# A change to a kernel

A Trainium2 kernel in raw Bass. Each change is traced through the code before it is run; then its result is given, and at the end why.

## The inputs

From the reference program:

~~~python
kernel_name = 'mk_adj_resnorm_d4_adj_r2_343e44'
~~~

The reference program's inputs, by name, type and shape:

~~~text
x: float32 [32, 256, 384]
adj: bool [32, 256, 256]
L0_gnn_W: float32 [12, 384, 32]
L0_gnn_b: float32 [32]
L0_gnn_w_src: float32 [12, 32, 1]
L0_gnn_w_dst: float32 [12, 32, 1]
L0_gnn_H_w: float32 [384, 384]
L0_gnn_H_b: float32 [384]
L1_gnn_Wq: float32 [384, 384]
L1_gnn_bq: float32 [384]
L1_gnn_Wk: float32 [384, 384]
L1_gnn_bk: float32 [384]
L1_gnn_Wv: float32 [384, 384]
L1_gnn_bv: float32 [384]
L1_gnn_Wf: float32 [384, 384]
L1_gnn_bf: float32 [384]
L2_gnn_W: float32 [12, 384, 32]
L2_gnn_b: float32 [32]
L2_gnn_w_src: float32 [12, 32, 1]
L2_gnn_w_dst: float32 [12, 32, 1]
L2_gnn_H_w: float32 [384, 384]
L2_gnn_H_b: float32 [384]
L3_gnn_W: float32 [12, 384, 32]
L3_gnn_b: float32 [32]
L3_gnn_w_src: float32 [12, 32, 1]
L3_gnn_w_dst: float32 [12, 32, 1]
L3_gnn_H_w: float32 [384, 384]
L3_gnn_H_b: float32 [384]
~~~

## The kernel

This version passes the check below. Parts that the changes do not touch are left out, as marked.

~~~python
import concourse.bass as bass
from concourse import mybir
from contextlib import ExitStack
P = 128
WSCALE = 64.0
EPS = 1e-5
NEG = 9.0e15
class Graph:
    def __init__(self, pairs, layer, half, parity):
        self.pairs, self.layer, self.half, self.p = pairs, layer, half, parity
        self.s = half * 2 + parity
    def moved(self, halves, parity):
# ... lines 13 to 20 left out
    def prev(self):
        return self.moved(0, 0) if self.p == 1 else self.moved(-1, 1)
    def before(self):
        return self.moved(-1, self.p)
# ... lines 25 to 30 left out
class Signal:
    def __init__(self, sem, graphs, layers, per=1):
        self.sem, self.graphs, self.layers, self.per = sem, graphs, layers, per
    def at(self, graph, k=None):
        base = sum(self.per * self.graphs for layer in self.layers if layer < graph.layer)
        if graph.layer not in self.layers:
            return base
        value = graph.s * self.per + (base + (self.per if k is None else k))
        return max(value, 0) if isinstance(value, int) else value
# ... lines 40 to 44 left out
    def at(self, graph):
        if graph.layer < 0:
            return 0
        return graph.half * 16 + (graph.layer * 16 * (self.graphs // 2) + 16)
def residual_graph_layers(nc, a, out):
    f32, f16, bf16, u8 = mybir.dt.float32, mybir.dt.float16, mybir.dt.bfloat16, mybir.dt.uint8
    ALU, ACT, AX = mybir.AluOpType, mybir.ActivationFunctionType, mybir.AxisListType
    B, N, C = a["x"].shape
    NT, KC = N // P, C // P
    HEADS = 12
# ... lines 55 to 58 left out
    DH = C // MH
    DV = DH + 1
    LAYERS, ATT = 4, 1
    GATS = tuple(layer for layer in range(LAYERS) if layer != ATT)
    NW = 4
# ... lines 64 to 69 left out
    with ctx:
        def sb(name, shape, dt=f32):
            return ctx.enter_context(nc.sbuf_tensor(name, shape, dt))
        def sem(name):
            return ctx.enter_context(nc.semaphore(name))
# ... lines 75 to 77 left out
        mask = sb("mask", [P, 2, NT, N], u8)
        x_hi = sb("x_hi", [P, 2, KC, N], f16)
        x_lo = sb("x_lo", [P, 2, KC, N], f16)
# ... lines 81 to 90 left out
        ones12 = sb("ones12", [HEADS, P])
        row_pq = sb("row_pq", [4, 4])
        row_in = sb("row_in", [4, C])
        row_hi = sb("row_hi", [4, C], f16)
        bias_row = sb("bias_row", [4, 2, C], f16)
        pick_row = sb("pick_row", [4, 2, P], f16)
        bias_col = sb("bias_col", [P, 2, KC])
        minus_half = sb("minus_half", [P, NT])
        wscale = sb("wscale", [P, NT, HEADS, 1])
        one = sb("one", [P, KC, 1])
        minus_one = sb("minus_one", [P, NT])
        eps_whole = sb("eps_whole", [P, NT])
        eps_half = sb("eps_half", [P, NT])
        sd = sb("sd", [P, NT, 2 * HEADS])
        d_max = sb("d_max", [HEADS, 1])
        d_max_diag = sb("d_max_diag", [HEADS, HEADS])
        s_pos = sb("s_pos", [HEADS, N])
# ... lines 108 to 113 stand in the diff
        neg_adj = sb("neg_adj", [P, 2, NT, N], f16)
        rden = sb("rden", [P, NT, HEADS])
        row_max = sb("row_max", [P, 2, NT])
        settled = sb("settled", [P, NT])
        stats = sb("stats", [P, NT, 6])
        mean_var = sb("mean_var", [P, NT, 2])
        var_eps = sb("var_eps", [P, NT])
        rstd = sb("rstd", [P, NT])
        mean_rstd = sb("mean_rstd", [P, NT])
        shift = sb("shift", [P, NT])
        h_sb = sb("h_sb", [P, NT, HEADS, EV])
        buf_a = sb("buf_a", [P, NW * NT * N // 2])
        buf_b = sb("buf_b", [P, 2, 2 * NT * HEADS * EV])
        buf_c = sb("buf_c", [P, 2 * NT * C])
        buf_d = sb("buf_d", [P, 2 * NT * C])
        buf_e = sb("buf_e", [P, NT * HEADS * EV])
        buf_f = sb("buf_f", [P, NT * C])
# ... lines 131 to 135 left out
        ps_t, ps_h, ps_b, ps_o = ps("ps_t"), ps("ps_h"), ps("ps_b"), ps("ps_o")
        t_flat = ps_t[:, :, :].rearrange("p t c -> p (t c)")
        tr_ps = t_flat[:, 0:KC * N].rearrange("p (k n) -> p k n", k=KC)
# ... lines 139 to 171 left out
        def project(slot, hi, lo, layer, tile=None, bias=None):
            for t in range(NT) if tile is None else (tile,):
                last = split_product(ps_h[:, t, 0:C], lambda k: hi[:, k, t * P:(t + 1) * P],
                                     lambda k: lo[:, k, t * P:(t + 1) * P], slot, bias is not None)
                if bias is not None:
                    last = add_bias(ps_h[:, t, 0:C], layer, bias)
# ... lines 178 to 196 left out
        def normalise_factors(graph, eps):
# ... lines 198 to 203 left out
            nc.gpsimd.tensor_tensor(mean_rstd[:, :], mean_var[:, :, 0], rstd[:, :], ALU.mult)\
                .then_inc(mr_ready.sem, 1)
            nc.gpsimd.wait_ge(mr_ready.sem, mr_ready.at(graph))
            nc.gpsimd.tensor_tensor(shift[:, :], mean_rstd[:, :], minus_one[:, :], ALU.mult)\
                .then_inc(shift_ready.sem, 1)
        def normalise_apply(graph):
            nc.scalar.wait_ge(shift_ready.sem, shift_ready.at(graph))
            nc.scalar.wait_ge(saved.of(graph), saved.at(graph.before()))
            for t in range(NT):
                nc.scalar.activation(x_out[:, graph.p, t, :], y[:, t, :], ACT.Identity, bias=shift[:, t:t + 1],
                                     scale=rstd[:, t:t + 1]).then_inc(normed.sem, 1)
        w_att = buf_a[:, :].bitcast(f16).rearrange("p (i t n) -> p i t n", i=NW, t=NT)
# ... lines 216 to 228 left out
        sT_ps = t_flat[0:HEADS, N:2 * N]
        dT_ps = t_flat[0:HEADS, 2 * N:3 * N]
# ... lines 231 to 242 left out
        dmax_ps_ready = Signal(sem("dmax_ps_ready"), B, GATS)
        s_hi_ready = Signal(sem("s_hi_ready"), B, GATS)
        parts_ready = Signal(sem("parts_ready"), B, GATS)
        above_ready = Signal(sem("above_ready"), B, GATS)
        v_scaled = Signal(sem("v_scaled"), B, GATS)
        gv_scaled = Signal(sem("gv_scaled"), B, GATS)
        vals_hi = Signal(sem("vals_hi"), B, GATS)
        gvals_ready = Signal(sem("gvals_ready"), B, GATS)
        gvals_hi = Signal(sem("gvals_hi"), B, GATS)
        neg_adj_ready = Signal(sem("neg_adj_ready"), B, GATS)
        half_scaled = Signal(sem("half_scaled"), B, GATS, 2)
        half_read = Signal(sem("half_read"), B, GATS, 2)
        drel_ready = Signal(sem("drel_ready"), B, GATS)
        gd_ready = Signal(sem("gd_ready"), B, GATS)
        h_sb_ready = Signal(sem("h_sb_ready"), B, GATS)
        d64_ready = Signal(sem("d64_ready"), B, GATS)
        vals_ready = Signal(sem("vals_ready"), B, GATS)
        gate_ps_ready = Signal(sem("gate_ps_ready"), B, GATS, NT)
# ... lines 261 to 267 stand in the diff
        zexp_ready = Signal(sem("zexp_ready"), B, GATS)
        zpos_ready = Signal(sem("zpos_ready"), B, GATS)
# ... lines 270 to 275 stand in the diff
                for q in range(2)]
        probsT = [buf_b[:, 1, V_WORDS:V_WORDS + NT * N].bitcast(f16).rearrange("p (r t q) -> p r t q", r=2, t=NT),
                  neg_adj[:, :, :, :]]
        qT = [buf_c[:, q * NT * C:(q + 1) * NT * C].bitcast(f16).rearrange("p (r k n) -> p r k n", r=2, k=KC)
              for q in range(2)]
        kT = [b.bitcast(f16).rearrange("p (r k n) -> p r k n", r=2, k=KC)
              for b in (h_sb[:, :, :, :].rearrange("p t h e -> p (t h e)")[:, 0:NT * C], buf_d[:, 0:NT * C])]
        att = buf_e[:, 0:NT * C].rearrange("p (t h e) -> p t h e", t=NT, h=MH)
        att_flat = buf_e[:, 0:NT * C].rearrange("p (t c) -> p t c", t=NT)
        att_parts = buf_g[:, 0:NT * C].bitcast(f16).rearrange("p (i k n) -> p i k n", i=2, k=KC)
        att_hi, att_lo = att_parts[:, 0], att_parts[:, 1]
        neg_mask = [buf_f[:, 0:NT * N // 2].bitcast(bf16).rearrange("p (t k) -> p t k", t=NT),
                    buf_d[:, NT * C:NT * C + NT * N // 2].bitcast(bf16).rearrange("p (t k) -> p t k", t=NT)]
        qk_raw = buf_b[:, 0, V_WORDS:V_WORDS + KC * N].rearrange("p (k n) -> p k n", k=KC)
        qk_ps = ps_h[:, :, :].rearrange("p t c -> p (t c)")[:, 0:KC * N].rearrange("p (k n) -> p k n", k=KC)
        negm_ready = Signal(sem("negm_ready"), B, (ATT,))
        q_ps_ready = Signal(sem("q_ps_ready"), B, (ATT,))
        q_ready = Signal(sem("q_ready"), B, (ATT,))
# ... lines 294 to 322 left out
        def splits_until(layer, which):
            return order.index((layer, which)) + 1
        def load_weights(sp, layer, which):
            i = order.index((layer, which))
# ... lines 327 to 329 left out
        def split_weights_hi(act, layer, which):
            i = order.index((layer, which))
            act.wait_ge(w_loaded[i % 2], 16 * (i // 2 + 1))
            nc.scalar.activation(w_hi[:, slot_of[layer, which]], w_stage[:, i % 2], ACT.Copy, scale=WSCALE)\
                .then_inc(w_hi_ready, 1)
        def split_weights_lo(dve, layer, which):
            i = order.index((layer, which))
            dve.wait_ge(w_hi_ready, i + 1)
            nc.vector.scalar_tensor_tensor(w_lo[:, slot_of[layer, which]], w_stage[:, i % 2], WSCALE,
                                           w_hi[:, slot_of[layer, which]], op0=ALU.mult, op1=ALU.subtract)\
# ... lines 340 to 361 left out
        def prepare_rows(dve, layer):
# ... lines 363 to 367 left out
            chain(nc.vector.tensor_scalar(row_in[:, :], row_in[:, :], WSCALE, None, ALU.mult))
            chain(nc.vector.tensor_copy(row_hi[:, :], row_in[:, :]))
            chain(nc.vector.tensor_scalar(row_in[:, :], row_in[:, :], row_pq[:, 0:1], None, ALU.mult))
            chain(nc.vector.scalar_tensor_tensor(bias_row[:, layer % 2], row_hi[:, :], row_pq[:, 1:2],
                                                 row_in[:, :], op0=ALU.mult, op1=ALU.add))
            if layer == ATT:
                last = nc.vector.tensor_scalar(bias_col[:, 0, :], bias_col[:, 0, :], 1.0 / DH ** 0.5, None, ALU.mult)
            else:
                for i in range(2):
                    w = w_score[:, i, :].rearrange("p (k o) -> p k o", o=1).to_broadcast([P, KC, HEADS])
                    last = nc.vector.tensor_tensor(score_mat[:, layer % 2, :, i * HEADS:(i + 1) * HEADS],
                                                   head_of[:, :, :], w, ALU.mult)
# ... lines 380 to 384 left out
        def load_x(sp, g):
# ... lines 386 to 388 left out
            sp.wait_ge(xt_ready.sem, xt_ready.at(g.before()))
            src = x_dram[g.s] if g.layer == 0 else x_all[:, g.s]
            sp.dma_start(x_in[:, g.p], src).then_inc(x_loaded.of(g), 16)
        def load_res(sp, g):
            sp.wait_ge(y_ready.sem, y_ready.at(g.before()))
# ... lines 394 to 405 left out
        def is_gat(g):
            return g.layer in GATS
# ... lines 408 to 411 left out
        def pipeline(eng, layer, first, step, last):
# ... lines 413 to 416 left out
            with eng.Fori(2, B // 2 - 1) as i:
# ... lines 418 to 461 left out
        with nc.Block() as block:
            @block.sync
            def _(sp):
                def step(g):
# ... lines 466 to 469 left out
                    if exists(g.prev()):
                        store(sp, g.prev())
# ... lines 472 to 482 left out
                sp.wait_ge(saved.of(END.prev()), saved.at(END.prev()))
                sp.wait_ge(saved.of(END), saved.at(END))
            @block.tensor
            def _(pe):
# ... lines 487 to 489 left out
                def values(g, t):
                    if t == 0:
                        pe.wait_ge(lo_ready.sem, lo_ready.at(g))
                        pe.wait_ge(gate_t_ready.sem, gate_t_ready.at(g.prev()))
# ... lines 494 to 508 left out
                                                    score_mat[:, g.layer % 2, k, :], start=(k == 0), stop=(k == KC - 1))
                    last.then_inc(sd_ps_ready.sem, 1)
                def transpose_scores(g):
                    pe.wait_ge(sd_ready.sem, sd_ready.at(g))
                    for dst, c in ((sT_ps, 0), (dT_ps, HEADS)):
                        for t in range(NT):
                            last = nc.tensor.transpose(dst[:, t * P:(t + 1) * P], sd[:, t, c:c + HEADS], ident[:, :])
                    last.then_inc(sdt_ready.sem, 1)
                def broadcast_dmax(g):
                    pe.wait_ge(diag_ready.sem, diag_ready.at(g))
                    nc.tensor.matmul(dmax_ps, ones12[:, :], d_max_diag[:, :], start=True, stop=True)\
                        .then_inc(dmax_ps_ready.sem, 1)
                def gate(g, t):
                    if t == 0:
                        if g.begins_layer():
                            pe.wait_ge(w_lo_ready, splits_until(g.layer, H))
                        pe.wait_ge(h_sb_ready.sem, h_sb_ready.at(g))
                    project(slot_of[g.layer, H], x_hi[:, g.p], x_lo[:, g.p], g.layer, t, bias=1).then_inc(gate_ps_ready.sem, 1)
# ... lines 527 to 533 stand in the diff
                    last.then_inc(bcast_ready.sem, 1)
                def sum_neighbours(g, j):
                    if j == 0:
                        pe.wait_ge(vals_ready.sem, vals_ready.at(g))
                        pe.wait_ge(gvals_ready.sem, gvals_ready.at(g))
                        pe.wait_ge(neg_adj_ready.sem, neg_adj_ready.at(g))
                    if 2 * j % HALF == 0:
                        pe.wait_ge(half_read.sem, half_read.at(g, 2 * j // HALF))
                        heads = slice(2 * j, 2 * j + HALF)
                        for t in range(NT):
                            for m in range(NT):
                                for r in range(2):
                                    nc.tensor.matmul(sums[:, t, :, 1, :], neg_adj[:, g.p, m, t * P:(t + 1) * P],
# ... lines 547 to 553 stand in the diff
                                    last = nc.tensor.matmul(
                                        sums[:, t, h % HALF].rearrange("p r e -> p (r e)"),
                                        w_att[:, h % NW, m, t * P:(t + 1) * P], vals[g.p][:, r, m, h, :],
                                        start=False, stop=(m == NT - 1 and r == 1), skip_group_check=True)
                        last.then_inc(summed.sem, 1)
                def gat_step(g):
                    n, ahead = g.next(), g.next().next()
                    for j in range(PAIRS):
                        if exists(n):
                            if j < NT:
                                values(n, j)
                            elif j == 2:
                                transpose_th(n)
                            elif j == 3:
                                scores(n)
                            elif j == 5:
                                broadcast_dmax(n)
                                gate(n, 1)
                                broadcast_s(n, 0)
                                if exists(ahead):
                                    pe.wait_ge(drel_ready.sem, drel_ready.at(n))
# ... lines 575 to 599 left out
                def project_v(g):
                    project(slot_of[ATT, WV], x_hi[:, g.p], x_lo[:, g.p], g.layer, bias=0)\
                        .then_inc(v_ps_ready.sem, 1)
                def score(g, h):
# ... lines 604 to 609 left out
                    for t in range(NT):
                        dst = ps_b[:, h % 2, t * N:(t + 1) * N]
# ... lines 612 to 616 left out
                def transpose_probs(g, h):
                    pe.wait_ge(p_ready.sem, p_ready.at(g, h + 1))
                    for t in range(NT):
                        for k in range(NT):
                            last = nc.tensor.transpose(ps_b[:, h % 2, k * N + t * P:k * N + (t + 1) * P],
                                                       probs[:, h % 2, t, k * P:(k + 1) * P], ident[:, :])
                    last.then_inc(pt_ps_ready.sem, 1)
                def attend(g, h):
                    pe.wait_ge(pt_lo_ready.sem, pt_lo_ready.at(g, h + 1))
                    if h == 0:
                        pe.wait_ge(v_ready.sem, v_ready.at(g))
                        pe.wait_ge(att_ready.sem, att_ready.at(g.prev()))
# ... lines 629 to 639 left out
                def project_out(g, t):
                    if t == 0:
                        pe.wait_ge(attlo_ready.sem, attlo_ready.at(g))
                    project(slot_of[ATT, WF], att_hi, att_lo, g.layer, t, bias=1).then_inc(out_ready.sem, 1)
                def att_step(g):
                    n, b, ahead = g.next(), g.prev(), g.next().next()
                    for h in range(MH):
                        transpose_probs(g, h)
                        if h == 0:
                            pe.wait_ge(lo_ready.sem, lo_ready.at(n))
                            pe.wait_ge(y_ready.sem, y_ready.at(b.prev()))
# ... lines 651 to 671 left out
                def first(g):
# ... lines 673 to 681 left out
                    pe.wait_ge(drel_ready.sem, drel_ready.at(g))
# ... lines 683 to 709 left out
                def att_to_gat(g):
                    n, b, ahead = g.next(), g.prev(), g.next().next()
                    for h in range(MH):
                        transpose_probs(g, h)
                        if h == 0:
                            pe.wait_ge(y_ready.sem, y_ready.at(b.prev()))
# ... lines 716 to 737 left out
                    pe.wait_ge(drel_ready.sem, drel_ready.at(n))
                    transpose_att(g)
                    pe.wait_ge(pt_lo_ready.sem, pt_lo_ready.at(g))
                    broadcast_s(n, 0)
                    broadcast_s(n, 1)
                    pe.wait_ge(gate_t_ready.sem, gate_t_ready.at(n))
                    pe.wait_ge(attlo_ready.sem, attlo_ready.at(g))
                    transpose_x(ahead)
                    project_out(g, 0)
                    project_out(g, 1)
                    pe.wait_ge(y_ready.sem, y_ready.at(g))
                for layer in range(LAYERS):
                    if layer == ATT:
                        pipeline(pe, layer, att_step, att_step, att_to_gat)
                    else:
                        pipeline(pe, layer, first if layer == 0 else gat_step, gat_step,
                                 gat_to_att if layer + 1 == ATT else gat_step)
            @block.scalar
            def _(act):
                def load_mask(g):
# ... lines 758 to 764 stand in the diff
                    act.wait_ge(xt_ready.sem, xt_ready.at(g))
                    if is_att(g.before()):
                        act.wait_ge(k_ps_ready.sem, k_ps_ready.at(g.before()))
                        act.wait_ge(v_ps_ready.sem, v_ps_ready.at(g.before()))
                    else:
                        act.wait_ge(gate_ps_ready.sem, gate_ps_ready.at(g.before()))
                    nc.scalar.activation(x_hi[:, g.p], tr_ps, ACT.Copy).then_inc(hi_ready.sem, 1)
                def tanh_h(g):
                    act.wait_ge(h_ready.sem, h_ready.at(g))
                    nc.scalar.activation(th, ps_h[:, :, 0:C], ACT.Tanh, scale=1.0 / WSCALE).then_inc(th_ready.sem, 1)
                def keep_thT(g):
                    act.wait_ge(tht_ready.sem, tht_ready.at(g))
                    nc.scalar.activation(thT, tr_ps, ACT.Copy).then_inc(tht_sb_ready.sem, 1)
                def keep_h(g):
                    act.wait_ge(hb_ready.sem, hb_ready.at(g))
                    act.wait_ge(vals_ready.sem, vals_ready.at(g.prev()))
                    act.wait_ge(gvals_ready.sem, gvals_ready.at(g.prev()))
                    nc.scalar.activation(h_sb[:, :, :, 0:E], ps_h[:, :, 0:C].rearrange("p t (h e) -> p t h e", e=E), ACT.Copy)\
                        .then_inc(h_sb_ready.sem, 1)
                def exp_gd(g):
                    act.wait_ge(drel_ready.sem, drel_ready.at(g))
                    nc.scalar.activation(D[:, :, :], below[:, :, :], ACT.Exp, scale=-0.2)
                    nc.scalar.activation(G[:, :, :], below[:, :, :], ACT.Exp, scale=-0.8)
                    nc.scalar.activation(b_node[:, g.p], above[:, :, :], ACT.Exp, scale=-0.8).then_inc(gd_ready.sem, 1)
                def negate_adj(g):
                    act.wait_ge(mask_loaded.of(g), mask_loaded.at(g))
                    nc.scalar.activation(neg_adj[:, g.p], mask[:, g.p], ACT.Copy, scale=-1.0)\
                        .then_inc(neg_adj_ready.sem, 1)
                def keep_vals_hi(g):
                    act.wait_ge(v_scaled.sem, v_scaled.at(g))
                    nc.scalar.activation(vals[g.p][:, 0, :, :, 0:EV], h_sb[:, :, :, :], ACT.Copy)\
                        .then_inc(vals_hi.sem, 1)
                def keep_gvals_hi(g):
                    act.wait_ge(gv_scaled.sem, gv_scaled.at(g))
                    nc.scalar.activation(vals[g.p][:, 0, :, :, EV:2 * EV], gvals, ACT.Copy).then_inc(gvals_hi.sem, 1)
                def gate_tanh(g):
                    act.wait_ge(gate_ps_ready.sem, gate_ps_ready.at(g))
                    act.wait_ge(gated_ready.sem, gated_ready.at(g.before()))
                    nc.scalar.activation(gate4[:, g.p], ps_h[:, :, 0:C], ACT.Tanh, scale=0.5 / WSCALE)\
                        .then_inc(gate_t_ready.sem, 1)
                def gate_scale(g):
                    act.wait_ge(gate_t_ready.sem, gate_t_ready.at(g))
                    nc.scalar.activation(gate4[:, g.p], gate4[:, g.p], ACT.Copy, scale=0.25, bias=0.25)\
                        .then_inc(gate_ready.sem, 1)
                def exp_z(g):
# ... lines 810 to 819 stand in the diff
                        for which in (WV, WF) if g.layer + 1 == ATT else (W, H):
                            split_weights_hi(act, g.layer + 1, which)
                    if exists(n):
                        tanh_h(n)
# ... lines 824 to 829 stand in the diff
                    if exists(ahead):
                        split_hi(ahead)
                    if exists(n):
                        keep_vals_hi(n)
                        keep_gvals_hi(n)
                        gate_scale(n)
                    if exists(b):
                        normalise_apply(b)
                def keep_q(g):
                    act.wait_ge(q_ps_ready.sem, q_ps_ready.at(g))
                    act.wait_ge(k_split.sem, k_split.at(g.prev()))
                    for e in range(KC):
                        last = nc.scalar.activation(qk_raw[:, e, :], qk_ps[:, e, :], ACT.Identity,
                                                    bias=bias_col[:, 0, e:e + 1], scale=1.0 / (WSCALE * DH ** 0.5))
                    last.then_inc(q_ready.sem, 1)
                def keep_v_hi(g):
                    act.wait_ge(v_ps_ready.sem, v_ps_ready.at(g))
                    src = ps_h[:, :, 0:C].rearrange("p t (h e) -> p t h e", e=DH)
                    nc.scalar.activation(v_sb[g.p][:, 0, :, :, 0:DH], src, ACT.Copy, scale=1.0 / WSCALE)\
                        .then_inc(v_hi_ready.sem, 1)
                def exp_scores(g, h):
                    act.wait_ge(max_ready.sem, max_ready.at(g, h + 1))
                    act.wait_ge(pt_ps_ready.sem, pt_ps_ready.at(g, h - 1))
                    for t in range(NT):
                        last = nc.scalar.activation(probs[:, h % 2, t, :], ps_b[:, h % 2, t * N:(t + 1) * N],
                                                    ACT.Exp, bias=row_max[:, h % 2, t:t + 1])
                    last.then_inc(p_ready.sem, 1)
                def keep_probsT_hi(g, h):
                    act.wait_ge(pt_ps_ready.sem, pt_ps_ready.at(g, h + 1))
                    act.wait_ge(att_ps_ready.sem, att_ps_ready.at(g, h - 1))
                    nc.scalar.activation(probsT[h % 2][:, 0].rearrange("p t q -> p (t q)"), ps_b[:, h % 2, :],
                                         ACT.Copy).then_inc(pt_hi_ready.sem, 1)
                def att_split_hi(g):
                    act.wait_ge(attT_ready.sem, attT_ready.at(g))
                    act.wait_ge(out_ready.sem, out_ready.at(g.prev()))
                    nc.scalar.activation(att_hi[:, :, :], tr_ps, ACT.Copy).then_inc(atthi_ready.sem, 1)
                def att_step(g):
                    n, b, ahead = g.next(), g.prev(), g.next().next()
# ... lines 868 to 870 left out
                    if is_att(b):
                        normalise_apply(b.prev())
# ... lines 873 to 889 left out
                    keep_probsT_hi(g, 5)
                    exp_scores(n, 0)
                def first(g):
                    if g.layer == 0:
                        load_mask(g)
                        split_hi(g)
                        tanh_h(g)
                        keep_thT(g)
                        keep_h(g)
                        negate_adj(g)
                        exp_gd(g)
                        keep_vals_hi(g)
                        gate_tanh(g)
                        split_hi(g.next())
                        keep_gvals_hi(g)
                        gate_scale(g)
                    gat_step(g)
# ... lines 907 to 912 stand in the diff
                    split_weights_hi(act, ATT, WK)
# ... lines 914 to 919 stand in the diff
                    exp_scores(n, 0)
                def att_to_gat(g):
                    n, b, ahead = g.next(), g.prev(), g.next().next()
                    load_mask(n)
                    keep_probsT_hi(g, 0)
                    exp_scores(g, 1)
                    normalise_apply(b.prev())
                    keep_probsT_hi(g, 1)
                    exp_scores(g, 2)
                    att_split_hi(b)
                    act.wait_ge(attT_ready.sem, attT_ready.at(b))
                    tanh_h(n)
                    keep_probsT_hi(g, 2)
                    exp_scores(g, 3)
                    keep_thT(n)
                    keep_h(n)
                    keep_probsT_hi(g, 3)
# ... lines 937 to 959 left out
            def _(dve):
# ... lines 961 to 967 left out
                def max_targets(g):
# ... lines 969 to 973 left out
                    nc.vector.tensor_scalar(d_max_diag[:, :], ident[0:HEADS, 0:HEADS], d_max[:, 0:1], None, ALU.mult)\
                        .then_inc(diag_ready.sem, 1)
                def split_s(g):
                    part = lambda q: s_parts[32 * q:32 * q + HEADS, g.p, :]
                    dve.wait_ge(spos_ready.sem, spos_ready.at(g))
                    nc.vector.tensor_copy(part(0), s_pos[:, :]).then_inc(s_hi_ready.sem, 1)
                    dve.wait_ge(s_hi_ready.sem, s_hi_ready.at(g))
                    nc.vector.tensor_tensor(part(1), s_pos[:, :], part(0), ALU.subtract).then_inc(parts_ready.sem, 1)
                def relative_scores(g):
                    dve.wait_ge(dmax_ps_ready.sem, dmax_ps_ready.at(g))
                    m = dmax_ps.rearrange("p (o h) -> p o h", o=1).to_broadcast([P, NT, HEADS])
                    nc.vector.tensor_tensor(above[:, :, :], sd[:, :, 0:HEADS], m, ALU.add).then_inc(above_ready.sem, 1)
                    nc.vector.tensor_tensor(below[:, :, :], m, sd[:, :, HEADS:2 * HEADS], ALU.subtract)
                    dve.wait_ge(above_ready.sem, above_ready.at(g))
                    nc.vector.tensor_scalar(above[:, :, :], above[:, :, :], 0.0, None, ALU.max)\
                        .then_inc(drel_ready.sem, 1)
                def weights(g, j):
                    if j == 0:
# ... lines 992 to 999 stand in the diff
                                w_att[:, h % NW, m, :], ps_b[:, j % 2, i * N:(i + 1) * N], below[:, m, h:h + 1],
                                mask[:, g.p, m, :], op0=ALU.is_lt, op1=ALU.mult)
                        last.then_inc(w_ready.sem, 1)
                def keep_vals_lo(g):
                    dve.wait_ge(vals_hi.sem, vals_hi.at(g))
                    nc.vector.tensor_tensor(vals[g.p][:, 1, :, :, 0:EV], h_sb[:, :, :, :],
                                            vals[g.p][:, 0, :, :, 0:EV], ALU.subtract).then_inc(vals_ready.sem, 1)
                def weigh_half(g, half):
                    heads = slice(half * HALF, (half + 1) * HALF)
                    b = b_node[:, g.p, :, heads].rearrange("p t (h o) -> p t h o", o=1).to_broadcast([P, NT, HALF, EV])
                    dve.wait_ge(summed.sem, summed.at(g, (half + 1) * HALF))
                    if half == 0:
                        dve.wait_ge(tht_ready.sem, tht_ready.at(g.next()))
                    nc.vector.tensor_tensor(weighed[:, :, heads, :], sums[:, :, :, 0, :], b, ALU.mult)\
                        .then_inc(half_scaled.sem, 1)
                    dve.wait_ge(half_scaled.sem, half_scaled.at(g, half + 1))
                    nc.vector.tensor_tensor(weighed[:, :, heads, :], weighed[:, :, heads, :], sums[:, :, :, 1, :],
                                            ALU.subtract).then_inc(half_read.sem, 1)
                def gat_divide(g):
# ... lines 1019 to 1023 left out
                    dve.wait_ge(gated_ready.sem, gated_ready.at(g.prev()))
                    nc.vector.tensor_tensor(z, weighed[:, :, :, 0:E], r.to_broadcast([P, NT, HEADS, E]), ALU.mult)\
                        .then_inc(z_ready.sem, 1)
                def elu(g):
                    dve.wait_ge(zexp_ready.sem, zexp_ready.at(g))
                    nc.vector.tensor_scalar(z_flat, z_flat, 0.0, -1.0, ALU.max, ALU.add).then_inc(zpos_ready.sem, 1)
                    dve.wait_ge(zpos_ready.sem, zpos_ready.at(g))
                    nc.vector.scalar_tensor_tensor(z_exp, z_exp, 1.0, z_flat, op0=ALU.min, op1=ALU.add)\
                        .then_inc(elu_ready.sem, 1)
                def normalise_rows(g):
                    normalise_stats(g)
                    settle(g)
                    normalise_moments(g)
                def gat_step(g):
                    n, b, ahead = g.next(), g.prev(), g.next().next()
                    if is_gat(b):
                        gat_divide(b)
                    weights(g, 1)
# ... lines 1042 to 1050 stand in the diff
                    if exists(n):
                        keep_scores(n)
                    weights(g, 5)
                    if exists(n):
                        max_targets(n)
                        split_s(n)
                        relative_scores(n)
                    if exists(b):
                        normalise_rows(b)
                    if exists(n):
                        if prepares_next(g):
                            prepare_rows(dve, g.layer + 1)
                        weights(n, 0)
                    if exists(ahead):
                        split_lo(ahead)
                    if exists(n):
                        keep_vals_lo(n)
                def negate_mask(g):
                    dve.wait_ge(mask_loaded.of(g), mask_loaded.at(g))
                    dve.wait_ge(s_ready.sem, s_ready.at(g.before()))
                    nc.vector.tensor_scalar(neg_mask[g.p], mask[:, g.p], -1.0, NEG, ALU.add, ALU.mult)\
                        .then_inc(negm_ready.sem, 1)
                def keep_k(g):
                    dve.wait_ge(k_ps_ready.sem, k_ps_ready.at(g))
                    dve.wait_ge(q_split.sem, q_split.at(g))
                    for e in range(KC):
                        last = nc.vector.tensor_scalar(qk_raw[:, e, :], qk_ps[:, e, :], 1.0 / WSCALE,
                                                       bias_col[:, 1, e:e + 1], ALU.mult, ALU.add)
                    last.then_inc(k_ready.sem, 1)
                def max_scores(g, h):
                    dve.wait_ge(s_ready.sem, s_ready.at(g, h + 1))
                    dve.wait_ge(p_ready.sem, p_ready.at(g, h - 1))
                    nc.vector.tensor_reduce(row_max[:, h % 2, :], ps_b[:, h % 2, :].rearrange("p (t k) -> p t k", t=NT),
                                            AX.X, ALU.max, negate=True).then_inc(max_ready.sem, 1)
                def keep_probsT_lo(g, h):
                    dve.wait_ge(pt_hi_ready.sem, pt_hi_ready.at(g, h + 1))
                    nc.vector.tensor_tensor(probsT[h % 2][:, 1].rearrange("p t q -> p (t q)"), ps_b[:, h % 2, :],
                                            probsT[h % 2][:, 0].rearrange("p t q -> p (t q)"), ALU.subtract)\
                        .then_inc(pt_lo_ready.sem, 1)
                def keep_v_lo(g):
                    dve.wait_ge(v_hi_ready.sem, v_hi_ready.at(g))
                    nc.vector.scalar_tensor_tensor(v_sb[g.p][:, 1, :, :, 0:DH],
                                                   ps_h[:, :, 0:C].rearrange("p t (h e) -> p t h e", e=DH),
                                                   1.0 / WSCALE, v_sb[g.p][:, 0, :, :, 0:DH],
                                                   op0=ALU.mult, op1=ALU.subtract).then_inc(v_ready.sem, 1)
                def att_divide(g):
                    dve.wait_ge(att_ps_ready.sem, att_ps_ready.at(g))
                    dve.wait_ge(attT_ready.sem, attT_ready.at(g.prev()))
# ... lines 1099 to 1102 left out
                    nc.vector.tensor_tensor(att, o[:, :, :, 0:DH], r.to_broadcast([P, NT, MH, DH]), ALU.mult)\
# ... lines 1104 to 1108 left out
                def add_residual(g):
                    dve.wait_ge(out_ready.sem, out_ready.at(g))
                    dve.wait_ge(res_loaded.of(g), res_loaded.at(g))
                    dve.wait_ge(normed.sem, normed.at(g.prev()))
                    nc.vector.scalar_tensor_tensor(y[:, :, :], ps_h[:, :, 0:C], 1.0 / WSCALE, x_res[:, g.p],
                                                   op0=ALU.mult, op1=ALU.add).then_inc(y_ready.sem, 1)
# ... lines 1115 to 1117 left out
                def att_step(g):
                    n, b, ahead = g.next(), g.prev(), g.next().next()
# ... lines 1120 to 1156 left out
                def first(g):
                    if g.layer == 0:
                        split_lo(g)
                        keep_scores(g)
                        max_targets(g)
                        split_s(g)
                        relative_scores(g)
                        weights(g, 0)
                        keep_vals_lo(g)
                        split_lo(g.next())
                    gat_step(g)
                def gat_to_att(g):
                    n, b, ahead = g.next(), g.prev(), g.next().next()
                    gat_divide(b)
                    ones_column(n)
                    weights(g, 1)
                    elu(b)
                    dve.wait_ge(gate_ps_ready.sem, gate_ps_ready.at(g))
                    split_weights_lo(dve, ATT, WQ)
# ... lines 1176 to 1184 stand in the diff
                    negate_mask(n)
                    split_lo(ahead)
                    gat_divide(g)
                    max_scores(n, 0)
                    max_scores(n, 1)
                    elu(g)
                    ones_column(ahead)
                def att_to_gat(g):
                    n, b, ahead = g.next(), g.prev(), g.next().next()
                    att_divide(b)
                    keep_probsT_lo(g, 0)
                    max_scores(g, 2)
                    keep_probsT_lo(g, 1)
                    att_split_lo(b)
                    max_scores(g, 3)
                    keep_probsT_lo(g, 2)
                    max_scores(g, 4)
# ... lines 1202 to 1214 left out
                    weights(n, 0)
# ... lines 1216 to 1228 left out
            def _(pool):
                def gat_back(g):
# ... lines 1231 to 1236 left out
                    nc.gpsimd.tensor_tensor(z_exp, z_flat, gate4[:, g.p], ALU.mult)\
                        .then_inc(gated_ready.sem, 1)
                    pool.wait_ge(gated_ready.sem, gated_ready.at(g))
                    pool.wait_ge(normed.sem, normed.at(g.prev()))
                    nc.gpsimd.tensor_tensor(y[:, :, :], z_exp, x_res[:, g.p], ALU.add).then_inc(y_ready.sem, 1)
                def scale_values(g):
# ... lines 1243 to 1246 left out
                    nc.gpsimd.tensor_tensor(h_sb[:, :, :, E:EV], d, wscale[:, :, :, :], ALU.mult)\
                        .then_inc(d64_ready.sem, 1)
                    nc.gpsimd.tensor_tensor(h_sb[:, :, :, 0:E], h_sb[:, :, :, 0:E],
                                            d.to_broadcast([P, NT, HEADS, E]), ALU.mult).then_inc(v_scaled.sem, 1)
                    pool.wait_ge(v_scaled.sem, v_scaled.at(g))
                    pool.wait_ge(d64_ready.sem, d64_ready.at(g))
                    if is_att(g.prev()):
                        pool.wait_ge(out_ready.sem, out_ready.at(g.prev().prev()))
                    nc.gpsimd.tensor_tensor(gvals, h_sb[:, :, :, :], gg.to_broadcast([P, NT, HEADS, EV]), ALU.mult)\
# ... lines 1256 to 1258 left out
                    pool.wait_ge(gv_scaled.sem, gv_scaled.at(g))
                    nc.gpsimd.tensor_tensor(vals[g.p][:, 1, :, :, EV:2 * EV], gvals,
                                            vals[g.p][:, 0, :, :, EV:2 * EV], ALU.subtract).then_inc(gvals_ready.sem, 1)
                ones = one[:, :, :].to_broadcast([P, KC, N])
                def split_q(g):
                    pool.wait_ge(q_ready.sem, q_ready.at(g))
                    pool.wait_ge(s_ready.sem, s_ready.at(g.before()))
                    nc.gpsimd.tensor_tensor(qT[g.p][:, 0], qk_raw[:, :, :], ones, ALU.mult).then_inc(q_hi_ready.sem, 1)
                    pool.wait_ge(q_hi_ready.sem, q_hi_ready.at(g))
                    nc.gpsimd.tensor_tensor(qT[g.p][:, 1], qk_raw[:, :, :], qT[g.p][:, 0], ALU.subtract)\
                        .then_inc(q_split.sem, 1)
                def split_k(g):
                    pool.wait_ge(k_ready.sem, k_ready.at(g))
                    if is_gat(g.prev()):
                        pool.wait_ge(vals_ready.sem, vals_ready.at(g.prev()))
                        pool.wait_ge(gvals_ready.sem, gvals_ready.at(g.prev()))
                    nc.gpsimd.tensor_tensor(kT[g.p][:, 0], qk_raw[:, :, :], ones, ALU.mult).then_inc(k_hi_ready.sem, 1)
# ... lines 1276 to 1285 stand in the diff
                            split_k(n)
                    if exists(n) and is_gat(n):
                        scale_values(n)
                    if exists(b):
                        normalise_factors(b, eps_half[:, :] if is_gat(b) else eps_whole[:, :])
                    if is_att(n) and is_gat(g):
                        split_k(n)
                    if exists(n) and is_gat(n):
                        keep_gvals_lo(n)
                def first(g):
                    if g.layer == 0:
                        scale_values(g)
                        keep_gvals_lo(g)
                    step(g)
                for layer in range(LAYERS):
                    pipeline(pool, layer, first, step, step)
                gat_back(END)
                normalise_factors(END, eps_half[:, :])
# ... lines 1304 to 1345 left out
~~~

## The check

Each version is built for the chip and then run in the instruction-level simulator with its race detector on. The run must end, and the outputs must be finite and agree with the reference within bounds. A version can fail by a data race, a semaphore race, a deadlock, NaN or inf, wrong values, a read of memory that it has not written, or a refusal by the build. The simulator fills memory that was never written with NaN and refuses most reads of bytes that still belong to an earlier tile.

## Change 1, to the kernel above

~~~diff
--- before.py
+++ after.py
@@ -108,6 +108,7 @@
         s_parts = sb("s_parts", [64, 2, N], f16)
         below = sb("below", [P, NT, HEADS])
         above = sb("above", [P, NT, HEADS])
+        over = sb("over", [P, NT, N], bf16)
         G = sb("G", [P, NT, HEADS])
         D = sb("D", [P, NT, HEADS])
         b_node = sb("b_node", [P, 2, NT, HEADS])
@@ -261,7 +262,11 @@
         gate_t_ready = Signal(sem("gate_t_ready"), B, GATS)
         gate_ready = Signal(sem("gate_ready"), B, GATS)
         bcast_ready = Signal(sem("bcast_ready"), B, GATS, PAIRS)
-        w_ready = Signal(sem("w_ready"), B, GATS, HEADS)
+        SHIFTED = (3, 9)
+        w_ready = Signal(sem("w_ready"), B, GATS, HEADS - len(SHIFTED))
+        relu_ready = Signal(sem("relu_ready"), B, GATS, len(SHIFTED))
+        over_ready = Signal(sem("over_ready"), B, GATS, len(SHIFTED))
+        w_shifted = Signal(sem("w_shifted"), B, GATS, len(SHIFTED))
         summed = Signal(sem("summed"), B, GATS, HEADS)
         rden_ready = Signal(sem("rden_ready"), B, GATS)
         z_ready = Signal(sem("z_ready"), B, GATS)
@@ -270,6 +275,14 @@
         elu_ready = Signal(sem("elu_ready"), B, GATS)
         delta_ready = Signal(sem("delta_ready"), B, GATS)
         gated_ready = Signal(sem("gated_ready"), B, GATS)
+        def wait_weights(eng, g, h):
+            if h in SHIFTED:
+                eng.wait_ge(w_shifted.sem, w_shifted.at(g, SHIFTED.index(h) + 1))
+            else:
+                eng.wait_ge(w_ready.sem, w_ready.at(g, sum(i not in SHIFTED for i in range(h + 1))))
+        def wait_all_weights(eng, g):
+            eng.wait_ge(w_ready.sem, w_ready.at(g))
+            eng.wait_ge(w_shifted.sem, w_shifted.at(g))
         probs = buf_a[:, :].rearrange("p (i t k) -> p i t k", i=2, t=NT)
         V_WORDS = NT * MH * DV
         v_sb = [buf_b[:, q, 0:V_WORDS].bitcast(f16).rearrange("p (r t h e) -> p r t h e", r=2, t=NT, h=MH)
@@ -527,7 +540,11 @@
                 def broadcast_s(g, j):
                     if j == 0:
                         pe.wait_ge(parts_ready.sem, parts_ready.at(g))
-                    pe.wait_ge(w_ready.sem, w_ready.at(g, 2 * (j - 1)))
+                    if j < 2:
+                        wait_all_weights(pe, g.prev())
+                    else:
+                        wait_weights(pe, g, 2 * j - 4)
+                        wait_weights(pe, g, 2 * j - 3)
                     for h in range(2):
                         last = nc.tensor.matmul(ps_b[:, j % 2, h * N:(h + 1) * N], pick_head[:, 2 * j + h, :],
                                                 s_parts[:, g.p, :], start=True, stop=True)
@@ -547,7 +564,7 @@
                                                      vals[g.p][:, r, m, heads, EV:2 * EV],
                                                      start=(m == 0 and r == 0), stop=False, skip_group_check=True)
                     for h in (2 * j, 2 * j + 1):
-                        pe.wait_ge(w_ready.sem, w_ready.at(g, h + 1))
+                        wait_weights(pe, g, h)
                         for t in range(NT):
                             for m in range(NT):
                                 for r in range(2):
@@ -758,7 +775,7 @@
                     if is_att(g.before()):
                         act.wait_ge(negm_ready.sem, negm_ready.at(g.before()))
                     else:
-                        act.wait_ge(w_ready.sem, w_ready.at(g.before()))
+                        wait_all_weights(act, g.before())
                     src = adjT_dram if is_gat(g) else adj_dram
                     act.dma_start(mask[:, g.p], src[g.s]).then_inc(mask_loaded.of(g), 16)
                 def split_hi(g):
@@ -810,10 +827,26 @@
                     act.wait_ge(z_ready.sem, z_ready.at(g))
                     act.wait_ge(y_ready.sem, y_ready.at(g.prev()))
                     nc.scalar.activation(z_exp, z_flat, ACT.Exp).then_inc(zexp_ready.sem, 1)
+                def differences(g, h):
+                    act.wait_ge(drel_ready.sem, drel_ready.at(g))
+                    act.wait_ge(bcast_ready.sem, bcast_ready.at(g, h // 2 + 1))
+                    if h == SHIFTED[0]:
+                        act.wait_ge(w_shifted.sem, w_shifted.at(g.prev()))
+                    else:
+                        act.wait_ge(w_shifted.sem, w_shifted.at(g, SHIFTED.index(h)))
+                    for m in range(NT):
+                        last = nc.scalar.activation(over[:, m, :], ps_b[:, h // 2 % 2, h % 2 * N:(h % 2 + 1) * N],
+                                                    ACT.Relu, bias=below[:, m, h:h + 1], scale=-1.0)
+                    last.then_inc(relu_ready.sem, 1)
+                    act.wait_ge(relu_ready.sem, relu_ready.at(g, SHIFTED.index(h) + 1))
+                    nc.scalar.activation(over[:, :, :], over[:, :, :], ACT.Sign, scale=-1.0)\
+                        .then_inc(over_ready.sem, 1)
                 def gat_step(g):
                     n, b, ahead = g.next(), g.prev(), g.next().next()
                     if exists(n):
                         load_mask(n)
+                    if 3 in SHIFTED:
+                        differences(g, 3)
                     if is_gat(b):
                         exp_z(b)
                     if prepares_next(g):
@@ -824,6 +857,9 @@
                         keep_thT(n)
                         keep_h(n)
                         negate_adj(n)
+                    for h in SHIFTED:
+                        if h > 3:
+                            differences(g, h)
                     if exists(n):
                         exp_gd(n)
                         gate_tanh(n)
@@ -907,6 +943,8 @@
                 def gat_to_att(g):
                     n, b, ahead = g.next(), g.prev(), g.next().next()
                     load_mask(n)
+                    if 3 in SHIFTED:
+                        differences(g, 3)
                     exp_z(b)
                     act.wait_ge(gate_ps_ready.sem, gate_ps_ready.at(g))
                     split_weights_hi(act, ATT, WQ)
@@ -914,6 +952,9 @@
                     keep_v_hi(n)
                     act.wait_ge(rows_ready, ATT + 1)
                     keep_q(n)
+                    for h in SHIFTED:
+                        if h > 3:
+                            differences(g, h)
                     normalise_apply(b)
                     split_hi(ahead)
                     exp_z(g)
@@ -992,8 +1033,12 @@
                         dve.wait_ge(mask_loaded.of(g), mask_loaded.at(g))
                         dve.wait_ge(drel_ready.sem, drel_ready.at(g))
                     dve.wait_ge(bcast_ready.sem, bcast_ready.at(g, j + 1))
-                    for i in range(2):
-                        h = 2 * j + i
+                    if 2 * j + 1 in SHIFTED:
+                        dve.wait_ge(relu_ready.sem, relu_ready.at(g, SHIFTED.index(2 * j + 1) + 1))
+                    for h in (2 * j, 2 * j + 1):
+                        if h in SHIFTED:
+                            continue
+                        i = h % 2
                         dve.wait_ge(summed.sem, summed.at(g, h - NW + 1))
                         for m in range(NT):
                             last = nc.vector.scalar_tensor_tensor(
@@ -1042,9 +1087,9 @@
                     if is_gat(b):
                         elu(b)
                     for j in range(2, 5):
-                        weights(g, j)
                         if j == 3:
                             weigh_half(g, 0)
+                        weights(g, j)
                         if prepares_next(g) and j < 4:
                             which = ((WV, WF) if g.layer + 1 == ATT else (W, H))[j - 2]
                             split_weights_lo(dve, g.layer + 1, which)
@@ -1176,9 +1221,9 @@
                     split_weights_lo(dve, ATT, WK)
                     keep_v_lo(n)
                     for j in range(2, 5):
-                        weights(g, j)
                         if j == 3:
                             weigh_half(g, 0)
+                        weights(g, j)
                     normalise_rows(b)
                     weights(g, 5)
                     keep_k(n)
@@ -1276,10 +1321,25 @@
                     pool.wait_ge(k_hi_ready.sem, k_hi_ready.at(g))
                     nc.gpsimd.tensor_tensor(kT[g.p][:, 1], qk_raw[:, :, :], kT[g.p][:, 0], ALU.subtract)\
                         .then_inc(k_split.sem, 1)
+                def shifted_weights(g, h):
+                    pool.wait_ge(over_ready.sem, over_ready.at(g, SHIFTED.index(h) + 1))
+                    if h < NW:
+                        pool.wait_ge(summed.sem, summed.at(g.prev()))
+                    else:
+                        pool.wait_ge(summed.sem, summed.at(g, h - NW + 1))
+                    pool.wait_ge(neg_adj_ready.sem, neg_adj_ready.at(g))
+                    nc.gpsimd.tensor_tensor(w_att[:, h % NW], over[:, :, :], neg_adj[:, g.p], ALU.mult)\
+                        .then_inc(w_shifted.sem, 1)
                 def step(g):
                     n, b = g.next(), g.prev()
+                    if is_gat(g) and 3 in SHIFTED:
+                        shifted_weights(g, 3)
                     if is_gat(b):
                         gat_back(b)
+                    if is_gat(g):
+                        for h in SHIFTED:
+                            if h > 3:
+                                shifted_weights(g, h)
                     if is_att(n):
                         split_q(n)
                         if is_att(g):
~~~

### Trace

1. Hunks in order.
- `over`: new bf16 SBUF tensor `[P, NT, N]`.
- `SHIFTED = (3, 9)`. `w_ready` goes from 12 to 10 per graph; new semaphores `relu_ready`, `over_ready`, `w_shifted` have 2 per graph.
- New helpers `wait_weights` and `wait_all_weights`.
- `broadcast_s`: new waits before overwriting `ps_b[:, j % 2]`.
- `sum_neighbours`: per-head wait replaced.
- `load_mask`: waits for both weight semaphores.
- ACT `differences`: reads `ps_b` and `below`, writes `over` twice. Called in `gat_step` and `gat_to_att`.
- DVE `weights`: skips heads 3 and 9, waits on `relu_ready` at j=1 and j=4.
- DVE `weigh_half(g, 0)` moves ahead of `weights(g, 3)`, in two places.
- Pool `shifted_weights`: reads `over` and `neg_adj`, writes `w_att[:, h % NW]`. Called around `gat_back`.

2. Counts. `last.then_inc(w_ready.sem, 1)` sits inside the head loop, so one increment comes per unskipped head: 0,1 | 2 | 4,5 | 6,7 | 8 | 10,11, which is 10. `wait_weights` for h=2 asks 3, h=4 asks 4, h=8 asks 8, h=11 asks 10. Pool increments `w_shifted` once for head 3 and once for head 9, always in that order. `relu_ready` and `over_ready` get one each per `differences`. Each semaphore has one producing engine. `at` for an attention or nonexistent graph returns `base`, the total of earlier layers. The counts agree.

3. Values. The old weight was `(ps < below) * mask`. ACT gives `Relu(-ps + below)`, positive exactly when ps < below. The Trainium skill's ScalarE page says scale and bias are one fused multiply-add with a single rounding, so a nonzero normal difference stays nonzero, and bf16 keeps the fp32 exponent range. `Sign` with `scale=-1.0` then gives -1 or 0. Multiplying by `neg_adj`, which is -mask, gives mask or 0. The f16 result is exact. Equality gives 0 in both forms.

4. Legality. ACT reads PSUM and takes a `[P, 1]` bias `below[:, m, h:h + 1]`, the same column that DVE uses. Pool's operands `over`, `neg_adj`, `w_att` are all SBUF, each `[P, NT, N]`. No Pool operand is in PSUM. `over` adds NT*N*2 bytes per partition; the total cannot be formed from the printed lines, and the growth is small.

5. Is `over` guarded? Between its two passes ACT waits `relu_ready.at(g, index + 1)`. Both `m` slices come from one strict FIFO engine, and the increment is on the second. Pool reads after `over_ready`. Head 9's Relu waits `w_shifted.at(g, 1)`, so Pool has finished head 3. Head 3 of the next graph waits `w_shifted.at(g.prev())`, all of the earlier graph. Every reuse is closed.

6. Could ACT and DVE read one PSUM bank at once? Head 3 is in `ps_b[:, 1]` and head 9 in `ps_b[:, 0]`. DVE `weights(g, 1)` and `weights(g, 4)` wait `relu_ready` before their first read, so they start after ACT's reads. For head 3, the previous users of bank 1 were `weights(g.prev, 5)`; `broadcast_s(g, 1)` waited for all of that graph's weights. For head 9, `broadcast_s(g, 4)` waits heads 4 and 5, so DVE has left bank 0. The second pass, `Sign`, reads SBUF only.

7. PE overwriting `ps_b`. `broadcast_s(g, 3)` waits heads 2 and 3; head 3's `w_shifted` implies ACT's read is done. `broadcast_s(g, 5)` waits 6 and 7. The next graph's `broadcast_s(n, 0)` reuses bank 0, last read for heads 8 and 9, and `wait_all_weights` covers both. This holds.

8. Slots of `w_att`. Head 3 uses slot 3, previously head 11: Pool waits `summed.at(g.prev())`. Head 7 (DVE) waits `summed` 4, which includes head 3. Head 9 uses slot 1, previously head 5: Pool waits `summed.at(g, 6)`. The next head 1 waits `summed` at -2, i.e. 10 of the previous graph, including head 9. Ordered.

9. Aliases. `probs` shares `buf_a` with `w_att`. In `att_to_gat` PE issues `broadcast_s(n, 0)` and `(n, 1)` after the probability transposes, and `shifted_weights` depends on `bcast_ready` 2 through `over_ready`. Matmuls complete in program order, so Pool writes only after those reads. `probsT[1]` shares `neg_adj`; PE must have summed head 9 before it transposes the probabilities that go into `probsT[1]`, which implies Pool's read is over. `negate_adj(n)` rewriting the parity used by `g.prev()` comes after the mask DMA, whose issue waits `w_shifted` for that graph.

10. `below` is overwritten by `relative_scores(n)` on DVE. ACT's last read of it for g is head 9's Relu, and DVE already waited for that in `weights(g, 4)`. Closed.

11. Deadlock in `gat_step`? ACT's head 3 needs `drel_ready(g)`, `bcast_ready(g, 2)` and Pool's previous graph, all work of the previous step. DVE's `gat_divide(b)` needs none of it; `weights(g, 1)` then gets its relu, ACT's `exp_z(b)` follows, then `elu(b)`, then Pool's `gat_back(b)`. ACT's head 9 stands behind `tanh_h(n)`, `keep_thT(n)`, `keep_h(n)`: these need PE's `values`, `transpose_th` and the `hb_ready` increment, whose place is left out. PE up to j=3's front needs weights only up to head 5. `bcast_ready(g, 5)` needs heads 4 and 5. So `weights(g, 4)` waits on nothing that the printed lines place behind itself. PE's sum of pair 4 needs Pool's head 9, which needs `summed` 6 and `gat_back(b)` only.

12. The moved `weigh_half(g, 0)`: it waits `summed` for HALF heads and `tht_ready(g.next())`. With heads 0 to 5, those are weights j=0..2 plus Pool's head 3, all before it. Is an order lost by leaving `weights(g, 3)`? That call waited only `summed` 3 and 4 and a broadcast, and `summed` 6 is stronger. PE's pair 3 wants `half_read.at(g, 1)`, which now arrives sooner.

13. `broadcast_s(n, 0)` now waits all of g's weights rather than through head 9. In `gat_step` it follows `broadcast_dmax(n)`, which needs `max_targets(n)`, already after `weights(g, 5)` on DVE. Head 9 on Pool has no dependence on it. No cycle.

14. `gat_to_att`: ACT reaches head 9 after `keep_v_hi(n)` and `keep_q(n)`. `keep_q` needs `q_ps_ready` from PE lines that are left out. DVE splits WQ, WK and runs `keep_v_lo(n)` before `weights(g, 2)`, so the inputs for q are ready early. A cycle would need PE to project q after pair 4's sums; the printed lines do not show that. Pool's head 9 precedes `split_q(n)`, and `keep_k(n)` comes after `weights(g, 5)`, so that order is consistent.

15. Weighing. No fault appears in counts, banks, slots, aliases or values. The riskiest new access is ACT's read of the bank that DVE also reads, closed by `dve.wait_ge(relu_ready.sem, ...)`; the remaining doubt is the unseen PE order in `gat_to_att`, where a hang would show. The forecast is a pass.

Verdict before the run: it passes the check (chance of passing: 79 in 100).

### Result

The version passed the check.

## Why change 1 passed

A near version failed with a data race:

~~~text
PsumBankConflict: PSUM bank conflict (core 0): DVE READ(ps_b) and the earlier Activation READ(ps_b) both use PSUM bank 5, partitions 0-31, and nothing orders them: the earlier instruction is Activation instruction #19 and engine DVE is only synchronized with Activation instructions through #14.
Prior Instruction I-8733 : ACT Activation out=[dt.bfloat16@over_set+256:[[512, 128], [1, 256]]] in=[dt.float32@ps_b_set+768:[[1024, 128], [1, 256]], dt.float32@below_set+15:[[24, 128], [1, 1]], -1, 0] func=ActivationFunctionType.Relu  update:S[relu_ready]++1
[cut]
~~~

From that version to this one:

~~~diff
--- before.py
+++ after.py
@@ -263,5 +263,5 @@
         gate_ready = Signal(sem("gate_ready"), B, GATS)
         bcast_ready = Signal(sem("bcast_ready"), B, GATS, PAIRS)
-        SHIFTED = (3, 9, 11)
+        SHIFTED = (3, 9)
         w_ready = Signal(sem("w_ready"), B, GATS, HEADS - len(SHIFTED))
         relu_ready = Signal(sem("relu_ready"), B, GATS, len(SHIFTED))
@@ -1034,4 +1034,6 @@
                         dve.wait_ge(drel_ready.sem, drel_ready.at(g))
                     dve.wait_ge(bcast_ready.sem, bcast_ready.at(g, j + 1))
+                    if 2 * j + 1 in SHIFTED:
+                        dve.wait_ge(relu_ready.sem, relu_ready.at(g, SHIFTED.index(2 * j + 1) + 1))
                     for h in (2 * j, 2 * j + 1):
                         if h in SHIFTED:
@@ -1086,7 +1088,7 @@
                         elu(b)
                     for j in range(2, 5):
-                        weights(g, j)
                         if j == 3:
                             weigh_half(g, 0)
+                        weights(g, j)
                         if prepares_next(g) and j < 4:
                             which = ((WV, WF) if g.layer + 1 == ATT else (W, H))[j - 2]
@@ -1220,7 +1222,7 @@
                     keep_v_lo(n)
                     for j in range(2, 5):
-                        weights(g, j)
                         if j == 3:
                             weigh_half(g, 0)
+                        weights(g, j)
                     normalise_rows(b)
                     weights(g, 5)
~~~

The riskiest place is `ps_b` in PSUM, which ACT now reads beside DVE in the GAT layers too, as both already do in the attention layer. `differences` makes ACT read head 3 from `ps_b[:, 1]` while `weights(g, 1)` has DVE read head 2 from the other half of that bank. `bcast_ready` releases both engines, so without another wait nothing orders them.

The near version's message shows this. I-8733 writes `over_set+256`, reads `ps_b_set+768` (512 + 256: second half of `ps_b[:, 1]`) and takes its bias at `below_set+15` (12 + 3: m = 1, head 3). It is the Relu that raises `relu_ready`. The DVE instruction is cut from the message; it is likely the `scalar_tensor_tensor` of head 2.

The passing version adds `dve.wait_ge(relu_ready.sem, relu_ready.at(g, SHIFTED.index(2 * j + 1) + 1))` ahead of DVE's first read. That covers j = 1 (head 3) and j = 4 (head 9). The following `Sign` touches only SBUF. `broadcast_s` refills a bank only after `wait_weights` or `wait_all_weights`.

The deciding rule is in the message: two reads of one bank and partitions by different engines, unordered, conflict. The Trainium skill's PSUM page agrees, counting reads against reads and disjoint columns, and reports wrong data on trn2.

The trace in hindsight. The forecast was right. Step 6 decided it: it placed heads 3 and 9 in their banks and closed the ACT and DVE overlap with `relu_ready`.

Step 11 is false in "which needs `summed` 6 and `gat_back(b)` only": `shifted_weights(g, 9)` also waits `over_ready` 2 and `neg_adj_ready`.

Step 11's "all work of the previous step" rested on the left-out place of `broadcast_s(g, 1)`, and step 14's order of the q projection on left-out PE lines. The pass settles for the simulator that neither hangs.

To carry over. When part of a PSUM bank's readout moves to a second engine, check that one engine waits for the other's reads even when both only read and use different columns, because a shared data-ready semaphore starts both.
